# Attention pipeline rescheduled: one per-batch slot timeline replaces the three-way step body, with the norm and shift pieces split and the waits adjusted

A Trainium2 kernel in raw Bass, reviewed for correctness before it was run.

## The reference

~~~python
import numpy as np
import jax
import jax.numpy as jnp
def _softmax(x, axis=-1):
    return jax.nn.softmax(x, axis=axis)
def _gelu(x):
    return jax.nn.gelu(x, approximate=True)
def _silu(x):
    return jax.nn.silu(x)
def _sigmoid(x):
    return jax.nn.sigmoid(x)
def _layernorm(x, axis=-1, eps=1e-05):
    m = jnp.mean(x, axis=axis, keepdims=True)
    v = jnp.var(x, axis=axis, keepdims=True)
    return (x - m) / jnp.sqrt(v + eps)
def _scatter_add(tgt, idx, src, axis=0):
    return tgt.at[idx].add(src)
def _segment_sum(src, seg, n):
    return jax.ops.segment_sum(src, seg, n)
kernel_name = 'mk_hybrid_d1_jaxref_r8_c53c1b'
def setup_inputs(seed: int=0):
    np.random.seed(seed)
    _w = jnp.asarray
    def _L0_attn_a_setup():
        import jax, jax.numpy as jnp
        import numpy as np
        EMBED = 128
        HEADS = 16
        HEAD_DIM = EMBED // HEADS
        key = jax.random.key(seed)
        k1, k2, k3, k4, k5 = jax.random.split(key, 5)
        B, S = (2, 256)
        scale = 1.0 / np.sqrt(EMBED)
        return {'input_tensor': jax.random.normal(k1, (B, S, EMBED), dtype=jnp.float32), 'qkv_weight': jax.random.normal(k2, (3 * EMBED, EMBED), dtype=jnp.float32) * scale, 'qkv_bias': jax.random.normal(k3, (3 * EMBED,), dtype=jnp.float32) * 0.02, 'out_weight': jax.random.normal(k4, (EMBED, EMBED), dtype=jnp.float32) * scale, 'out_bias': jax.random.normal(k5, (EMBED,), dtype=jnp.float32) * 0.02}
    _L0_attn_a_in = _L0_attn_a_setup()
    def _L0_attn_b_setup():
        import jax, jax.numpy as jnp
        import numpy as np
        D = 128
        H = 16
        DH = D // H
        B, N = (4, 128)
        key = jax.random.key(seed)
        k0, k1, k2 = jax.random.split(key, 3)
        x = jax.random.normal(k0, (B, N, D), jnp.float32)
        Wkqv = jax.random.normal(k1, (H, D, 2 * D + DH), jnp.float32) * 0.02
        bkqv = jnp.zeros((H, 2 * D + DH), jnp.float32)
        Wp = jax.random.normal(k2, (D, D), jnp.float32) * 0.02
        bp = jnp.zeros((D,), jnp.float32)
        return {'x': x, 'Wkqv': Wkqv, 'bkqv': bkqv, 'Wp': Wp, 'bp': bp}
    _L0_attn_b_in = _L0_attn_b_setup()
    def _L0_ffn_setup():
        import jax, jax.numpy as jnp
        import numpy as np
        TOP_K = 2
        NUM_EXPERTS = 8
        B, T, H, F = (4, 256, 128, 512)
        key = jax.random.key(seed)
        ks = jax.random.split(key, 6)
        s_in = 1.0 / np.sqrt(H)
        s_ff = 1.0 / np.sqrt(F)
        return {'x': jax.random.normal(ks[0], (B, T, H), dtype=jnp.float32), 'router_w': jax.random.normal(ks[1], (NUM_EXPERTS, H), dtype=jnp.float32) * s_in, 'router_b': jax.random.normal(ks[2], (NUM_EXPERTS,), dtype=jnp.float32) * 0.01, 'gate_w': jax.random.normal(ks[3], (NUM_EXPERTS, F, H), dtype=jnp.float32) * s_in, 'up_w': jax.random.normal(ks[4], (NUM_EXPERTS, F, H), dtype=jnp.float32) * s_in, 'down_w': jax.random.normal(ks[5], (NUM_EXPERTS, H, F), dtype=jnp.float32) * s_ff}
    _L0_ffn_in = _L0_ffn_setup()
    _d = {'L0_attn_a_input_tensor': _L0_attn_a_in['input_tensor'], 'L0_attn_a_qkv_weight': _L0_attn_a_in['qkv_weight'], 'L0_attn_a_qkv_bias': _L0_attn_a_in['qkv_bias'], 'L0_attn_a_out_weight': _L0_attn_a_in['out_weight'], 'L0_attn_a_out_bias': _L0_attn_a_in['out_bias'], 'L0_attn_b_Wkqv': _L0_attn_b_in['Wkqv'], 'L0_attn_b_bkqv': _L0_attn_b_in['bkqv'], 'L0_attn_b_Wp': _L0_attn_b_in['Wp'], 'L0_attn_b_bp': _L0_attn_b_in['bp'], 'L0_ffn_router_w': _L0_ffn_in['router_w'], 'L0_ffn_router_b': _L0_ffn_in['router_b'], 'L0_ffn_gate_w': _L0_ffn_in['gate_w'], 'L0_ffn_up_w': _L0_ffn_in['up_w'], 'L0_ffn_down_w': _L0_ffn_in['down_w']}
    _x0 = _d['L0_attn_a_input_tensor']
    _d['L0_attn_a_input_tensor'] = jax.random.normal(jax.random.fold_in(jax.random.key(seed), 1), (8, 256, 128), dtype=_x0.dtype)
    del _x0
    return _d
def reference(L0_attn_a_input_tensor, L0_attn_a_qkv_weight, L0_attn_a_qkv_bias, L0_attn_a_out_weight, L0_attn_a_out_bias, L0_attn_b_Wkqv, L0_attn_b_bkqv, L0_attn_b_Wp, L0_attn_b_bp, L0_ffn_router_w, L0_ffn_router_b, L0_ffn_gate_w, L0_ffn_up_w, L0_ffn_down_w):
    def _L0_attn_a_ref(input_tensor, qkv_weight, qkv_bias, out_weight, out_bias):
        import jax, jax.numpy as jnp
        import numpy as np
        EMBED = 128
        HEADS = 16
        HEAD_DIM = EMBED // HEADS
        B, S, D = input_tensor.shape
        qkv = jnp.einsum('bsd,ed->bse', input_tensor, qkv_weight) + qkv_bias
        q, k, v = jnp.split(qkv, 3, axis=-1)
        def to_heads(t):
            return t.reshape(B, S, HEADS, HEAD_DIM).transpose(0, 2, 1, 3)
        q, k, v = (to_heads(q), to_heads(k), to_heads(v))
        scores = jnp.einsum('bhqd,bhkd->bhqk', q, k) / jnp.sqrt(jnp.float32(HEAD_DIM))
        probs = jax.nn.softmax(scores, axis=-1)
        attn = jnp.einsum('bhqk,bhkd->bhqd', probs, v)
        attn = attn.transpose(0, 2, 1, 3).reshape(B, S, D)
        out = jnp.einsum('bsd,ed->bse', attn, out_weight) + out_bias
        return out
    def _L0_attn_b_ref(x, Wkqv, bkqv, Wp, bp):
        import jax, jax.numpy as jnp
        import numpy as np
        D = 128
        H = 16
        DH = D // H
        B, N = (4, 128)
        Bm, Nm, Dm = x.shape
        y = jnp.einsum('bnd,hde->bhne', x, Wkqv) + bkqv[None, :, None, :]
        k = y[..., :Dm]
        q = y[..., Dm:2 * Dm]
        v = y[..., 2 * Dm:]
        A = jnp.einsum('bhnd,bhmd->bhnm', q, k) / jnp.sqrt(jnp.float32(Dm))
        mask = jnp.tril(jnp.ones((Nm, Nm), dtype=bool))
        A = jnp.where(mask[None, None], A, -jnp.inf)
        A = jax.nn.softmax(A, axis=-1)
        sa = jnp.einsum('bhnm,bhmd->bnhd', A, v).reshape(Bm, Nm, Dm)
        return sa @ Wp + bp
    def _L0_ffn_ref(x, router_w, router_b, gate_w, up_w, down_w):
        import jax, jax.numpy as jnp
        import numpy as np
        TOP_K = 2
        NUM_EXPERTS = 8
        B, T, H, F = (4, 256, 128, 512)
        logits = jnp.einsum('bth,eh->bte', x, router_w) + router_b
        topv, topi = jax.lax.top_k(logits, TOP_K)
        gates = jax.nn.softmax(topv, axis=-1)
        def body(acc, inputs):
            e, gw, uw, dw = inputs
            w = jnp.sum(gates * (topi == e), axis=-1)
            h = jax.nn.silu(jnp.einsum('bth,fh->btf', x, gw)) * jnp.einsum('bth,fh->btf', x, uw)
            y = jnp.einsum('btf,hf->bth', h, dw)
            return (acc + y * w[..., None], None)
        init = jnp.zeros_like(x)
        xs = (jnp.arange(NUM_EXPERTS), gate_w, up_w, down_w)
        out, _ = jax.lax.scan(body, init, xs)
        return out
    x = L0_attn_a_input_tensor
    x = x + _L0_attn_a_ref(_layernorm(x, axis=-1), L0_attn_a_qkv_weight, L0_attn_a_qkv_bias, L0_attn_a_out_weight, L0_attn_a_out_bias)
    x = x + _L0_ffn_ref(_layernorm(x, axis=-1), L0_ffn_router_w, L0_ffn_router_b, L0_ffn_gate_w, L0_ffn_up_w, L0_ffn_down_w)
    x = x + _L0_attn_b_ref(_layernorm(x, axis=-1), L0_attn_b_Wkqv, L0_attn_b_bkqv, L0_attn_b_Wp, L0_attn_b_bp)
    x = x + _L0_ffn_ref(_layernorm(x, axis=-1), L0_ffn_router_w, L0_ffn_router_b, L0_ffn_gate_w, L0_ffn_up_w, L0_ffn_down_w)
    return x
_drawn_inputs = setup_inputs
def setup_inputs(seed=0):
    import zlib
    import numpy as np
    out = dict(_drawn_inputs(seed))
    spreads = {'L0_attn_b_bkqv': (0.0, 0.1), 'L0_attn_b_bp': (0.0, 0.1)}
    factors = {}
    for name, (base, spread) in spreads.items():
        noise = np.random.default_rng([zlib.crc32(name.encode()), seed]).standard_normal(out[name].shape)
        drawn = base * np.exp(spread * noise) if base else spread * noise
        out[name] = jnp.asarray(drawn.astype(out[name].dtype))
    for name, factor in factors.items():
        out[name] = (out[name] * factor).astype(out[name].dtype)
    return out
~~~

## The kernel before

This version passed the check below.

Parts that the change does not touch are left out, as marked.

~~~python
from contextlib import ExitStack
import concourse.bass as bass
from concourse import mybir
ALU = mybir.AluOpType
ACT = mybir.ActivationFunctionType
AX_X = mybir.AxisListType.X
F32 = mybir.dt.float32
F32R = mybir.dt.float32r
BF16 = mybir.dt.bfloat16
I32 = mybir.dt.int32
U32 = mybir.dt.uint32
P = 128
BATCH, SEQ, D = 8, 256, 128
TOKENS = BATCH * SEQ
TILES = TOKENS // P
CH = SEQ // P
HEADS, DH = 16, 8
GROUPS = 4
QUAD = 32
VCOLS = 16
EXPERTS, TOPK, FF = 8, 2, 512
FCH = FF // P
SLOT_TILES = TILES * TOPK + EXPERTS
RING = 4
LN_EPS = 1e-5
MASKED = -1.0e30
# ... lines 27 to 32 left out
CONST, CONST_COLS = columns(dict(ident=P, ones=P, head=HEADS, group=GROUPS))
MOE_CONST, MOE_COLS = columns(dict(rank=EXPERTS, full=TILES, upto=EXPERTS * EXPERTS, tile_no=SLOT_TILES, row_no=P,
                                   part_no=1, digit=SLOT_TILES, pair_no=TOPK * TILES, pad_row=SLOT_TILES))
def behind(eng, sem, value):
    if isinstance(value, int) and value <= 0:
        return
    eng.wait_ge(sem, value)
def layer_norm_stats(nc, sem, x_res, mean_var, stats, rstd, work):
    moments, std_in, std_out = sem("moments"), sem("std_in"), sem("std_out")
    with nc.Block() as block:
        @block.vector
        def _(dve):
# ... lines 45 to 51 left out
            dve.wait_ge(moments, 2 * TILES)
            dve.tensor_scalar(rstd, mean_var[:, :, 1], LN_EPS, None, ALU.add).then_inc(std_in, 1)
            dve.wait_ge(std_out, 1)
            dve.reciprocal(rstd, rstd)
# ... lines 56 to 68 left out
def attention(nc, kept, causal, x_res, mean_var, rstd, stats, cst, ident, ident_bf, causal_bf, weights, split_w=None):
    scale = float((D if causal else DH) ** -0.5)
    UNITS = HEADS // 2 if causal else 4
    with ExitStack() as ctx:
        tag = "c" if causal else "a"
        def sb(name, shape, dt):
            return ctx.enter_context(nc.sbuf_tensor(f"{tag}_{name}", shape, dt))
        def sem(name):
            return kept.enter_context(nc.semaphore(f"{tag}_{name}"))
        WCOLS = HEADS * P if causal else 2 * GROUPS * 3 * QUAD
        w_hi = sb("w_hi", [P, WCOLS], F32R)
        w_lo = sb("w_lo", [P, WCOLS], F32R)
        V_COLS = P + HEADS if causal else P
# ... lines 82 to 91 left out
        if causal:
            with (nc.sbuf_tensor("c_wqT", [P, HEADS, P], F32) as wqT, nc.sbuf_tensor("c_wkT", [P, HEADS, P], F32) as wkT,
                  nc.sbuf_tensor("c_bq", [P, HEADS], F32) as bq, nc.sbuf_tensor("c_bk", [P, HEADS], F32) as bk,
                  nc.sbuf_tensor("c_bqk", [P, HEADS], F32) as bqk,
                  nc.psum_tensor("c_ps_m", [P, HEADS * P], F32) as ps_m, nc.psum_tensor("c_ps_c", [P, 512], F32) as ps_c):
# ... lines 97 to 128 left out
        else:
            with nc.sbuf_tensor("a_wqk", [P, WCOLS], F32) as wqk:
                def load_all(sp):
                    load(sp)
                    sp.dma_start(wqk[:, :], weights["wqk"]).then_inc(loaded, 16)
                    sp.dma_start(bias[:, 0:2 * GROUPS], weights["bqk"]).then_inc(loaded, 16)
                    gate_w, up_w, big, (gate_in, up_in, down_in), down_w = split_w
                    for w, w_in in ((gate_w, gate_in), (up_w, up_in)):
# ... lines 137 to 148 left out
        TWO = range(2)
        xn = sb("xn", [P, CH, P], F32)
        x_hi = [sb(f"x_hi{p}", [P, SEQ], F32R) for p in TWO]
        x_lo = [sb(f"x_lo{p}", [P, SEQ], F32R) for p in TWO]
        v_st = [sb(f"v_st{p}", [P, CH, HEADS, VCOLS], F32) for p in TWO]
        row_max = [sb(f"row_max{p}", [P, HEADS, CH], F32) for p in TWO]
        shift = [sb(f"shift{p}", [P, HEADS, CH], F32) for p in TWO]
        o_all = [sb(f"o_all{p}", [P, GROUPS, SEQ], F32) for p in TWO]
        r_inv = sb("r_inv", [P, HEADS], F32)
        att = sb("att", [P, HEADS, DH], F32)
        att_t = sb("att_t", [P, P], F32)
        ST_COLS = SEQ + P if causal else 2 * SEQ
        probs = sb("probs", [P, 8, ST_COLS], F32)
        if causal:
            t_hi = [sb(f"t_hi{p}", [P, HEADS, SEQ], F32R) for p in TWO]
            t_lo = [sb(f"t_lo{p}", [P, HEADS, SEQ], F32R) for p in TWO]
            neg_max = sb("neg_max", [HEADS, SEQ], F32R)
            u_row = [sb(f"u_row{p}", [P, CH, HEADS], F32) for p in TWO]
            pick = sb("pick", [HEADS, HEADS], F32R)
            m_row = sb("m_row", [P, HEADS, CH], F32)
        else:
            q_st = [sb(f"q_st{p}", [P, GROUPS, SEQ], F32R) for p in TWO]
            k_all = sb("k_all", [P, GROUPS, SEQ], F32)
            k_st = [sb(f"k_st{p}", [P, HEADS, SEQ], F32R) for p in TWO]
        def bank(name, n=1):
            return ctx.enter_context(nc.psum_tensor(f"{tag}_{name}", [P, 512 * n], F32))
# ... lines 175 to 179 left out
        consts_set = sem("consts_set")
        xn_ready, xt_done, xhi_ready, xlo_ready = sem("xn_ready"), sem("xt_done"), sem("xhi_ready"), sem("xlo_ready")
        v_done, v_ready, bias_added = sem("v_done"), sem("v_ready"), sem("bias_added")
        proj_done, proj_hi, proj_lo = sem("proj_done"), sem("proj_hi"), sem("proj_lo")
        s_done, max_done, shift_ready, shift_t_done, shift_set = (
            sem("s_done"), sem("max_done"), sem("shift_ready"), sem("shift_t_done"), sem("shift_set"))
        st_done, exp_done, o_done, o_kept = sem("st_done"), sem("exp_done"), sem("o_done"), sem("o_kept")
        ot_done, rinv_done, att_done, att_t_done, att_t_kept, out_done, res_done = (
            sem("ot_done"), sem("rinv_done"), sem("att_done"), sem("att_t_done"), sem("att_t_kept"),
            sem("out_done"), sem("res_done"))
        if causal:
            m_done, cut_begun, cut_done = sem("m_done"), sem("cut_begun"), sem("cut_done")
        else:
            k_spread, split_hi, split_lo = sem("k_spread"), sem("split_hi"), sem("split_lo")
        probs_ready = cut_done if causal else exp_done
        N_CONST = 6 if causal else 9
        SLOTS = 22
        UNIT_SLOT, SPREAD_SLOT, ST_SLOT, S_SLOT, AV_SLOT = 2, 3, 3, 6, 8
        END_SLOTS = {7: (0, 0), 9: (0, 1), 11: (0, 2), 13: (1, 0), 15: (1, 1), 17: (1, 2)}
        SPLIT_SLOTS = {10: 0, 16: 1}
        def pipeline(pieces, Fori):
            def step(i, parity, head, middle, tail):
                for s in range(SLOTS):
                    if head and s == 0:
                        pieces["norm"](i, parity)
                    if middle and s == 1:
                        pieces["shift"](i - 1, 1 - parity)
                    if head and s == 1:
                        pieces["v"](i, parity)
                    if head and 0 <= s - UNIT_SLOT < UNITS:
                        pieces["project"](i, parity, s - UNIT_SLOT)
                    if middle and 0 <= s - ST_SLOT < HEADS:
                        pieces["shifted"](i - 1, 1 - parity, s - ST_SLOT)
                    if head and not causal and 0 <= s - SPREAD_SLOT < HEADS // 2:
                        for h in range(2 * (s - SPREAD_SLOT), 2 * (s - SPREAD_SLOT) + 2):
                            pieces["spread_k"](i, parity, h)
                    if head and 0 <= s - S_SLOT < HEADS:
                        pieces["scores"](i, parity, s - S_SLOT)
                    if middle and s >= AV_SLOT and (s - AV_SLOT) % 4 == 0 and (s - AV_SLOT) // 4 < GROUPS:
                        pieces["values"](i - 1, 1 - parity, (s - AV_SLOT) // 4)
                    if tail and s in END_SLOTS:
                        pieces["end"](i - 2, parity, *END_SLOTS[s], i if head else None)
                    if head and not causal and s in SPLIT_SLOTS:
                        pieces["split"](i, SPLIT_SLOTS[s])
            step(0, 0, True, False, False)
            step(1, 1, True, True, False)
            with Fori(0, BATCH // 2 - 1) as pair:
                step(2 * pair + 2, 0, True, True, True)
                step(2 * pair + 3, 1, True, True, True)
            step(BATCH, 0, False, True, True)
            step(BATCH + 1, 1, False, False, True)
        def nothing(*_):
            pass
        with nc.Block() as block:
            @block.gpsimd
            def _(pool):
                for p in TWO:
                    pool.memset(v_st[p][:, :, :, DH:DH + 1], 1.0).then_inc(consts_set, 1)
                    pool.memset(v_st[p][:, :, :, DH + 1:VCOLS], 0.0).then_inc(consts_set, 1)
                def norm(b, p):
                    pool.wait_ge(xn_ready, b + 1)
                    for c in range(CH):
                        pool.tensor_tensor(x_res[:, b * CH + c, :], x_res[:, b * CH + c, :], bo[:, :],
                                           ALU.add).then_inc(bias_added, 1)
                def spread_k(b, p, h):
                    behind(pool, st_done, HEADS * (b - 1))
                    pool.wait_ge(proj_lo, b * UNITS + h // 8 + 1)
                    mask = cst("group")[0:3 * QUAD, h % 4:h % 4 + 1].to_broadcast([3 * QUAD, SEQ])
                    pool.tensor_tensor(k_st[p][0:3 * QUAD, h, :], k_all[0:3 * QUAD, h // 4, :], mask, ALU.mult
                                       ).then_inc(k_spread, 1)
                def split(i, n):
                    pool.wait_ge(split_hi, 2 * i + n + 1)
                    hi, lo = split_w[n]
                    pool.tensor_tensor(lo[:, i, :], lo[:, i, :].bitcast(F32), hi[:, i, :].bitcast(F32),
                                       ALU.subtract).then_inc(split_lo, 1)
                def shifted(b, p, h):
                    if causal:
                        pool.wait_ge(exp_done, HEADS * b + h + 1)
                        pool.sem_inc(cut_begun, 1)
                        slot, at = (h - h % 2) % 8, (0, SEQ)[h % 2]
                        diag = probs[:, slot:slot + 2, at:at + P]
                        pool.affine_select(out=diag, in_=diag, compare_op=ALU.is_ge, fill=0.0, base=0,
                                           pattern=[[0, 2], [1, P]], channel_multiplier=-1).then_inc(cut_done, 1)
                pipeline(dict(norm=norm, v=nothing, project=nothing, spread_k=spread_k, scores=nothing, split=split,
                              shifted=shifted, values=nothing, end=nothing, shift=nothing), pool.Fori)
            @block.scalar
            def _(act):
                def norm(b, p):
                    act.wait_ge(xt_done, b + 1)
                    behind(act, st_done, HEADS * (b - 1))
                    act.copy(x_hi[p][:, :], ps_p[1][:, 0:SEQ]).then_inc(xhi_ready, 1)
                def project(b, p, u):
                    act.wait_ge(proj_done, b * UNITS + u + 1)
                    if not causal and u < 2:
                        behind(act, k_spread, HEADS * b)
                    for r in range(2):
                        src = ps_p[u % 2][:, r * SEQ:(r + 1) * SEQ]
# ... lines 277 to 279 left out
                        elif u < 2:
                            dst, n, col = k_all[0:3 * QUAD, 2 * u + r, :].bitcast(F32R), 3 * QUAD, GROUPS + 2 * u + r
                        else:
                            dst, n, col = q_st[p][0:3 * QUAD, 2 * (u - 2) + r, :], 3 * QUAD, 2 * (u - 2) + r
                        last = act.activation(dst, src[0:n, :], ACT.Identity, bias=bias[0:n, col:col + 1])
                    last.then_inc(proj_hi, 1)
                def shifted(b, p, h):
                    n = HEADS * b + h
                    act.wait_ge(st_done, n + 1)
                    behind(act, o_done, GROUPS * b + h // 4 - 1)
                    if causal:
                        slot, width = (h - h % 2) % 8, (SEQ, P)[h % 2]
                        at = (0, SEQ)[h % 2]
                        act.activation(probs[:, slot:slot + 2, at:at + width],
                                       ps_st[h % 2][:, 0:2 * width].rearrange("p (n q) -> p n q", q=width),
                                       ACT.Exp, scale=scale).then_inc(exp_done, 1)
                    else:
                        act.activation(probs[:, h % 8, :], ps_st[h % 2][:, 0:ST_COLS], ACT.Exp, scale=scale
                                       ).then_inc(exp_done, 1)
                def shift_(b, p):
                    if not causal:
                        act.wait_ge(shift_set, 2 * b + 1)
                        for g in range(2, GROUPS):
                            last = act.copy(q_st[p][3 * QUAD:3 * QUAD + HEADS, g, :], ps_o[0:HEADS, 0:SEQ])
                        last.then_inc(shift_set, 1)
                def split(i, n):
                    hi, lo = split_w[n]
                    act.wait_ge(split_w[2], 3 * 16)
                    act.copy(hi[:, i, :], lo[:, i, :].bitcast(F32)).then_inc(split_hi, 1)
                def values(b, p, g):
                    act.wait_ge(o_done, GROUPS * b + g + 1)
                    act.copy(o_all[p][:, g, :], ps_o[:, 0:SEQ]).then_inc(o_kept, 1)
                def end(b, p, c, part, _):
                    if part == 1:
                        act.wait_ge(att_t_done, CH * b + c + 1)
                        act.copy(att_t[:, :], ps_x[:, 0:P]).then_inc(att_t_kept, 1)
                pipeline(dict(norm=norm, v=nothing, project=project, spread_k=nothing, scores=nothing, split=split,
                              shifted=shifted, values=values, end=end, shift=shift_), act.Fori)
            @block.vector
            def _(dve):
                dve.memset(ps_o[:, :], 0.0).then_inc(consts_set, 1)
                if causal:
                    dve.tensor_copy(pick[:, :], ident[0:HEADS, 0:HEADS]).then_inc(consts_set, 1)
                else:
                    for p in TWO:
                        dve.memset(q_st[p][3 * QUAD:P, :, :].bitcast(F32), 0.0).then_inc(consts_set, 1)
                        dve.tensor_copy(k_st[p][3 * QUAD:P, :, :],
                                        cst("head")[3 * QUAD:P, :].unsqueeze(2).to_broadcast([QUAD, HEADS, SEQ])
                                        ).then_inc(consts_set, 1)
                def norm(b, p):
                    behind(dve, xt_done, b)
                    for c in range(CH):
                        t = b * CH + c
                        mean = mean_var[:, t:t + 1, 0] if isinstance(t, int) else mean_var[:, bass.ds(t, 1), 0]
                        scl = rstd[:, t:t + 1] if isinstance(t, int) else rstd[:, bass.ds(t, 1)]
                        last = dve.tensor_scalar(xn[:, c, :], x_res[:, t, :], mean, scl, ALU.subtract, ALU.mult)
                    last.then_inc(xn_ready, 1)
                    dve.wait_ge(xhi_ready, b + 1)
                    dve.tensor_tensor(x_lo[p][:, :], ps_p[1][:, 0:SEQ], x_hi[p][:, :].bitcast(F32),
                                      ALU.subtract).then_inc(xlo_ready, 1)
                def v(b, p):
                    dve.wait_ge(v_done, b + 1)
                    for c in range(CH):
                        last = dve.tensor_tensor(v_st[p][:, c, :, 0:DH],
                                                 ps_x[:, c * V_COLS:c * V_COLS + P].rearrange("p (h d) -> p h d", d=DH),
                                                 bv[:, :].rearrange("p (h d) -> p h d", d=DH), ALU.add)
                    if causal:
                        for c in range(CH):
                            at = c * V_COLS + P
                            last = dve.tensor_tensor(u_row[p][:, c, :], ps_x[:, at:at + HEADS], u_bias[:, :], ALU.add)
                    last.then_inc(v_ready, 1)
                def project(b, p, u):
                    dve.wait_ge(proj_hi, b * UNITS + u + 1)
                    for r in range(2):
                        src = ps_p[u % 2][:, r * SEQ:(r + 1) * SEQ]
# ... lines 355 to 357 left out
                        elif u < 2:
                            a, z, col = 2 * QUAD, 3 * QUAD, GROUPS + 2 * u + r
                            hi = k_all[a:z, 2 * u + r, :].bitcast(F32R)
                            lo = hi
                        else:
                            a, z, col = QUAD, 2 * QUAD, 2 * (u - 2) + r
                            hi = q_st[p][a:z, 2 * (u - 2) + r, :]
# ... lines 365 to 367 left out
                    last.then_inc(proj_lo, 1)
                def scores(b, p, h):
                    dve.wait_ge(s_done, HEADS * b + h + 1)
                    if causal:
                        dve.tensor_reduce(row_max[p][:, h, 0:1], ps_s[h % 2][:, 0:P], AX_X, ALU.max)
                        dve.tensor_reduce(row_max[p][:, h, 1:2], ps_s[h % 2][:, P:P + SEQ], AX_X,
                                          ALU.max).then_inc(max_done, 1)
                    else:
                        dve.tensor_reduce(row_max[p][:, h, :], ps_s[h % 2][:, :].rearrange("p (c k) -> p c k", k=SEQ),
                                          AX_X, ALU.max).then_inc(max_done, 1)
                def shift_(b, p):
                    dve.wait_ge(max_done, HEADS * (b + 1))
                    if causal:
                        u = u_row[p][:, :, :].rearrange("p c h -> p h c")
                        dve.tensor_tensor(m_row[:, :, :], row_max[p][:, :, :], u, ALU.add).then_inc(m_done, 1)
                        dve.wait_ge(m_done, b + 1)
                        dve.tensor_tensor(shift[p][:, :, :], u, m_row[:, :, :], ALU.subtract).then_inc(shift_ready, 1)
                    else:
                        dve.tensor_scalar(shift[p][:, :, :], row_max[p][:, :, :], -1.0, None,
                                          ALU.mult).then_inc(shift_ready, 1)
                    dve.wait_ge(shift_t_done, b + 1)
                    if causal:
                        behind(dve, st_done, HEADS * b)
                        dve.tensor_copy(neg_max[:, :], ps_o[0:HEADS, 0:SEQ]).then_inc(shift_set, 1)
                    else:
                        for g in range(2):
                            last = dve.tensor_copy(q_st[p][3 * QUAD:3 * QUAD + HEADS, g, :], ps_o[0:HEADS, 0:SEQ])
                        last.then_inc(shift_set, 1)
                def end(b, p, c, part, _):
                    n = CH * b + c
                    if part == 0:
                        dve.wait_ge(ot_done, n + 1)
                        o = ps_x[:, :].rearrange("p (h r) -> p h r", r=QUAD)
                        dve.reciprocal(r_inv[:, :], o[:, :, DH]).then_inc(rinv_done, 1)
                        dve.wait_ge(rinv_done, n + 1)
                        dve.tensor_tensor(att[:, :, :], o[:, :, 0:DH],
                                          r_inv[:, :].unsqueeze(2).to_broadcast([P, HEADS, DH]), ALU.mult
                                          ).then_inc(att_done, 1)
                    if part == 2:
                        dve.wait_ge(out_done, n + 1)
                        dve.wait_ge(bias_added, n + 1)
                        dve.tensor_tensor(x_res[:, n, :], ps_x[:, 0:P], x_res[:, n, :], ALU.add).then_inc(res_done, 1)
                pipeline(dict(norm=norm, v=v, project=project, spread_k=nothing, scores=scores, split=nothing,
                              shifted=nothing, values=nothing, end=end, shift=shift_), dve.Fori)
            @block.tensor
            def _(pe):
                pe.wait_ge(consts_set, N_CONST)
                def three(out, hi_l, lo_l, hi_r, lo_r, first=True, last=True):
                    pe.matmul(out, hi_l, hi_r, start=first, stop=False)
                    pe.matmul(out, hi_l, lo_r, start=False, stop=False)
                    return pe.matmul(out, lo_l, hi_r, start=False, stop=last)
                def norm(b, p):
                    pe.wait_ge(xn_ready, b + 1)
                    behind(pe, proj_lo, UNITS * b)
                    for c in range(CH):
                        last = pe.transpose(ps_p[1][:, c * P:(c + 1) * P], xn[:, c, :], ident)
                    last.then_inc(xt_done, 1)
                def v(b, p):
                    pe.wait_ge(xlo_ready, b + 1)
                    for c in range(CH):
                        cols = slice(c * P, (c + 1) * P)
                        last = three(ps_x[:, c * V_COLS:(c + 1) * V_COLS], x_hi[p][:, cols], x_lo[p][:, cols],
                                     wv_hi[:, :], wv_lo[:, :])
                    last.then_inc(v_done, 1)
                def project(b, p, u):
                    behind(pe, proj_lo, b * UNITS + u - 1)
                    for r in range(2):
                        if causal:
                            cols, n = slice((2 * u + r) * P, (2 * u + r + 1) * P), P
                        else:
                            g = (GROUPS + 2 * u + r) if u < 2 else 2 * (u - 2) + r
                            cols, n = slice(g * 3 * QUAD, (g + 1) * 3 * QUAD), 3 * QUAD
                        last = three(ps_p[u % 2][0:n, r * SEQ:(r + 1) * SEQ], w_hi[:, cols], w_lo[:, cols],
                                     x_hi[p][:, :], x_lo[p][:, :])
                    last.then_inc(proj_done, 1)
                def scores(b, p, h):
                    behind(pe, max_done, HEADS * b + h - 1)
                    out = ps_s[h % 2]
                    if causal:
                        pe.wait_ge(proj_lo, b * UNITS + h // 2 + 1)
                        pe.matmul(out[:, 0:P], t_hi[p][:, h, 0:P], x_hi[p][:, 0:P], start=True, stop=False)
                        pe.matmul(out[:, 0:P], ident_bf, causal_bf, start=False, stop=True)
                        pe.matmul(out[:, P:P + SEQ], t_hi[p][:, h, P:SEQ], x_hi[p][:, :], start=True, stop=False)
                        last = pe.matmul(out[:, SEQ:SEQ + P], ident_bf, causal_bf, start=False, stop=True)
                    else:
                        pe.wait_ge(proj_lo, b * UNITS + 2 + h // 8 + 1)
                        pe.wait_ge(k_spread, HEADS * b + h + 1)
                        for c in range(CH):
                            last = pe.matmul(out[:, c * SEQ:(c + 1) * SEQ],
                                             q_st[p][0:3 * QUAD, h // 4, c * P:(c + 1) * P], k_st[p][0:3 * QUAD, h, :],
                                             start=True, stop=True)
                    last.then_inc(s_done, 1)
                def shift_(b, p):
                    pe.wait_ge(shift_ready, b + 1)
                    behind(pe, o_kept, GROUPS * b)
                    for c in range(CH):
                        last = pe.transpose(ps_o[0:HEADS, c * P:(c + 1) * P], shift[p][:, :, c], ident)
                    last.then_inc(shift_t_done, 1)
                def shifted(b, p, h):
                    n = HEADS * b + h
                    if h == 0:
                        pe.wait_ge(shift_set, b + 1 if causal else 2 * b + 2)
                    behind(pe, exp_done, n - 1)
                    out = ps_st[h % 2]
                    if causal:
# ... lines 473 to 478 left out
                        for n in range(2):
                            one = pair + n
                            last = pe.matmul(both[:, n, :], pick[:, one:one + 1].to_broadcast([HEADS, P]),
                                             neg_max[:, q], start=False, stop=(n == 1))
                    else:
                        for c in range(CH):
                            last = pe.matmul(out[:, c * SEQ:(c + 1) * SEQ], k_st[p][:, h, c * P:(c + 1) * P],
                                             q_st[p][:, h // 4, :], start=True, stop=True)
                    last.then_inc(st_done, 1)
                def values(b, p, g):
                    n = GROUPS * b + g
                    pe.wait_ge(probs_ready, 4 * (n + 1))
                    pe.wait_ge(v_ready, b + 1)
                    behind(pe, o_kept, n)
                    for c in range(CH):
                        for k in range(4):
                            pr = probs[:, 4 * (g % 2) + k, :]
                            rows = slice(k * QUAD, k * QUAD + VCOLS)
                            if causal and c == 1:
                                out, pr = ps_o[rows, P:SEQ], pr[:, SEQ:SEQ + P]
                            else:
                                out, pr = ps_o[rows, 0:SEQ], pr[:, c * SEQ:(c + 1) * SEQ]
                            last = pe.matmul(out, v_st[p][:, c, 4 * g + k, :], pr, start=(c == 0), stop=(c == CH - 1))
                    last.then_inc(o_done, 1)
                def end(b, p, c, part, i):
                    n = CH * b + c
                    if part == 0:
                        pe.wait_ge(o_kept, GROUPS * (b + 1))
                        if c == 1:
                            pe.wait_ge(res_done, n)
                        elif i is not None:
                            pe.wait_ge(v_ready, i + 1)
                        else:
                            behind(pe, res_done, n)
                        for g in range(GROUPS):
                            last = pe.transpose(ps_x[:, g * P:(g + 1) * P], o_all[p][:, g, c * P:(c + 1) * P], ident)
                        last.then_inc(ot_done, 1)
                    elif part == 1:
                        pe.wait_ge(att_done, n + 1)
                        pe.transpose(ps_x[:, 0:P], att[:, :, :].rearrange("p h d -> p (h d)"), ident).then_inc(att_t_done, 1)
                    else:
                        pe.wait_ge(att_t_kept, n + 1)
                        pe.matmul(ps_x[:, 0:P], att_t[:, :], wo[:, :], start=True, stop=True).then_inc(out_done, 1)
                pipeline(dict(norm=norm, v=v, project=project, spread_k=nothing, scores=scores, split=nothing,
                              shifted=shifted, values=values, end=end, shift=shift_), pe.Fori)
def experts(nc, kept, layer, x_res, mean_var, rstd, stats, cst, ident, ones_bf, below_bf, gate_w, up_w, down_w, router_w,
            router_b, moe_consts, xn_dram, y_dram, rings):
    with ExitStack() as ctx:
        def sb(name, shape, dt):
            return ctx.enter_context(nc.sbuf_tensor(f"m{layer}_{name}", shape, dt))
        def sem(name):
            return kept.enter_context(nc.semaphore(f"m{layer}_{name}"))
        tables = sb("tables", [P, MOE_COLS], F32)
        tables_in = sem("tables_in")
# ... lines 533 to 544 left out
        BEFORE = 16 * layer * (SLOT_TILES // RING)
        shape = [P, TILES, EXPERTS]
        def gather(pool, t):
            pool.indirect_dma_start(out=xs[t % RING][:, :], out_offset=None, in_=xn_dram[:, :],
                                    in_offset=bass.IndirectOffsetOnAxis(ap=src_row[:, t:t + 1], axis=0)
                                    ).then_inc(in_landed[t % RING], 16)
        with ExitStack() as rctx:
            def rb(name, shape, dt):
                return rctx.enter_context(nc.sbuf_tensor(f"m{layer}_{name}", shape, dt))
            PAIRS = TOPK * TILES
# ... lines 555 to 590 left out
            ps_t = [rctx.enter_context(nc.psum_tensor(f"m{layer}_ps_t{i}", [P, 512], F32)) for i in range(4)]
            ps_l = rctx.enter_context(nc.psum_tensor(f"m{layer}_ps_l", [P, 512], F32))
            ps_n = rctx.enter_context(nc.psum_tensor(f"m{layer}_ps_n", [P, 512], F32))
            ps_c = rctx.enter_context(nc.psum_tensor(f"m{layer}_ps_c", [P, 512], F32))
            ps_w = rctx.enter_context(nc.psum_tensor(f"m{layer}_ps_w", [P, 512], F32))
# ... lines 596 to 600 left out
            TPB = 4
            with nc.Block() as block:
# ... lines 603 to 609 left out
                def _(dve):
# ... lines 611 to 646 left out
                    then(dve.tensor_tensor(first_slot[:, :], end_tile[:, :], n_tiles[:, :], ALU.subtract))
                    then(dve.tensor_scalar(first_slot[:, :], first_slot[:, :], float(P), None, ALU.mult))
                    dve.wait_ge(counted, 2)
                    then(dve.tensor_tensor(place[:, :, :], ps_n[:, 0:TILES * EXPERTS].rearrange("p (t e) -> p t e", e=EXPERTS),
# ... lines 651 to 654 left out
                    then(dve.tensor_copy(slot_i[:, :], slot_f[:, :]))
                    then(dve.tensor_scalar(tile_i[:, :], slot_i[:, :], P.bit_length() - 1, None, ALU.arith_shift_right))
                    then(dve.tensor_scalar(in_tile_i[:, :], slot_i[:, :], P - 1, None, ALU.bitwise_and))
                    then(dve.tensor_copy(tile_of[:, :], tile_i[:, :]))
                    then(dve.tensor_copy(in_tile[:, :], in_tile_i[:, :]))
# ... lines 660 to 734 left out
                @block.gpsimd
                def _(pool):
                    pool.wait_ge(tiles_known, 1)
                    pool.tensor_tensor(named[:, :, 1, :], tile_is[:, :, :],
                                       table("pair_no").unsqueeze(2).to_broadcast([P, PAIRS, SLOT_TILES]), ALU.mult
                                       ).then_inc(named_hi, 1)
                    pool.wait_ge(xn_written, 16 * (TILES // TPB))
                    pool.wait_ge(rows_ready, 1)
                    for t in range(RING):
                        gather(pool, t)
        with ExitStack() as ectx:
            def eb(name, shape, dt):
                return ectx.enter_context(nc.sbuf_tensor(f"m{layer}_{name}", shape, dt))
            TWO = range(2)
            HALF = FF // 2
# ... lines 750 to 756 left out
            ps = [ectx.enter_context(nc.psum_tensor(f"m{layer}_ps{i}", [P, 512], F32)) for i in range(8)]
# ... lines 758 to 762 left out
            QUADS = SLOT_TILES // RING
            def quads(step, Fori):
                for j in range(RING):
                    step(0, j)
# ... lines 767 to 771 left out
            with nc.Block() as block:
# ... lines 773 to 839 left out
                def _(dve):
                    def low(t, p):
                        dve.wait_ge(hi_ready, t + 1)
                        dve.tensor_tensor(xs_lo[p][:, :], ps_x[:, 0:P], xs_hi[p][:, :].bitcast(F32),
# ... lines 844 to 878 left out
                @block.gpsimd
                def _(pool):
                    for t in range(SLOT_TILES + 2):
                        if t + RING < SLOT_TILES:
                            pool.wait_ge(t_done, t + 1)
                            gather(pool, t + RING)
                        if t >= 2:
                            pool.wait_ge(y_kept, t - 1)
                            pool.indirect_dma_start(
                                out=y_dram[:, :], out_offset=bass.IndirectOffsetOnAxis(ap=dst_row[:, t - 2:t - 1], axis=0),
                                in_=ys[(t - 2) % RING][:, :], in_offset=None).then_inc(out_landed[(t - 2) % RING], 16)
                @block.sync
                def _(sp):
# ... lines 892 to 898 left out
def hybrid_kernel(nc, ins, out):
    with ExitStack() as ctx:
        def sb(name, shape, dt):
            return ctx.enter_context(nc.sbuf_tensor(name, shape, dt))
        def sem(name):
            return ctx.enter_context(nc.semaphore(name))
# ... lines 905 to 915 left out
        xn_dram = nc.dram_tensor("xn_dram", (TOKENS, D), F32, kind="Internal").ap()
        y_dram = nc.dram_tensor("y_dram", (TOPK * TOKENS + SLOT_TILES * P, D), F32, kind="Internal").ap()
# ... lines 918 to 921 left out
        with nc.sbuf_tensor("to_cast", [P, 2, P], F32) as to_cast:
# ... lines 923 to 952 left out
def constants():
# ... lines 954 to 968 left out
    put(m, MOE_CONST, "digit", np.tile(EXPERTS ** (1 + np.arange(RING)), SLOT_TILES // RING))
# ... lines 970 to 975 left out
def kernel(**inputs):
# ... lines 977 to 1008 left out
    ins = {k: nc.dram_tensor(f"in_{k}", v.shape, mybir.dt.from_np(v.dtype), kind="ExternalInput").ap()
           for k, v in arrays.items()}
    out = nc.dram_tensor("out_x", (TILES * P, D), F32, kind="ExternalOutput").ap()
# ... lines 1012 to 1015 left out
~~~

## The change

The change describes each batch's attention work on a single timeline of slots, and overlays three batches by cutting that timeline into steps of 19 slots (plain) or 20 slots (causal). The normalisation splits into `center`, `norm` and `low`, and the shift into `shift` and `keep_shift`, so that each engine's part sits where its input should be ready. Scores, shifted scores and value products may now run across step boundaries, which shortens the steady step from 22 slots. `spread_k` waits per head instead of per batch, and the first projection gets its own wait on `xlo_ready` because `v` may now come later.

~~~diff
--- before.py
+++ after.py
@@ -192,36 +192,56 @@
         else:
             k_spread, split_hi, split_lo = sem("k_spread"), sem("split_hi"), sem("split_lo")
         probs_ready = cut_done if causal else exp_done
         N_CONST = 6 if causal else 9
-        SLOTS = 22
-        UNIT_SLOT, SPREAD_SLOT, ST_SLOT, S_SLOT, AV_SLOT = 2, 3, 3, 6, 8
-        END_SLOTS = {7: (0, 0), 9: (0, 1), 11: (0, 2), 13: (1, 0), 15: (1, 1), 17: (1, 2)}
-        SPLIT_SLOTS = {10: 0, 16: 1}
+        CENTER, NORM, LOW = 0, 2, 3
+        if causal:
+            STEP, UNIT_AT, V_AT, S_AT = 20, list(range(4, 4 + UNITS)), 4, 7
+        else:
+            STEP, UNIT_AT, V_AT, S_AT = 19, [3, 4, 5, 7], 6, 8
+        SPREAD_AT, SHIFT = 4, S_AT + HEADS + 1
+        ST_AT = SHIFT + 2
+        AV_AT = ST_AT + 4
+        END_AT = 45
+        SPLIT_AT = (12, 17)
         def pipeline(pieces, Fori):
+            def slot(b, p, at, newest):
+                if at == CENTER:
+                    pieces["center"](b, p)
+                if at == NORM:
+                    pieces["norm"](b, p)
+                if at == LOW:
+                    pieces["low"](b, p)
+                if at in UNIT_AT:
+                    pieces["project"](b, p, UNIT_AT.index(at))
+                if at == V_AT:
+                    pieces["v"](b, p)
+                if not causal and 0 <= at - SPREAD_AT < HEADS // 2:
+                    for h in range(2 * (at - SPREAD_AT), 2 * (at - SPREAD_AT) + 2):
+                        pieces["spread_k"](b, p, h)
+                if not causal and at in SPLIT_AT:
+                    pieces["split"](b, SPLIT_AT.index(at))
+                if at == SHIFT:
+                    pieces["shift"](b, p)
+                if at == SHIFT + 1:
+                    pieces["keep_shift"](b, p)
+                if 0 <= at - ST_AT < HEADS:
+                    pieces["shifted"](b, p, at - ST_AT)
+                if 0 <= at - S_AT < HEADS:
+                    pieces["scores"](b, p, at - S_AT)
+                if 0 <= at - AV_AT < 4 * GROUPS and (at - AV_AT) % 4 == 0:
+                    pieces["values"](b, p, (at - AV_AT) // 4)
+                if 0 <= at - END_AT < 6 * CH and (at - END_AT) % 2 == 0:
+                    pieces["end"](b, p, (at - END_AT) // 6, (at - END_AT) % 6 // 2, newest)
             def step(i, parity, head, middle, tail):
-                for s in range(SLOTS):
-                    if head and s == 0:
-                        pieces["norm"](i, parity)
-                    if middle and s == 1:
-                        pieces["shift"](i - 1, 1 - parity)
-                    if head and s == 1:
-                        pieces["v"](i, parity)
-                    if head and 0 <= s - UNIT_SLOT < UNITS:
-                        pieces["project"](i, parity, s - UNIT_SLOT)
-                    if middle and 0 <= s - ST_SLOT < HEADS:
-                        pieces["shifted"](i - 1, 1 - parity, s - ST_SLOT)
-                    if head and not causal and 0 <= s - SPREAD_SLOT < HEADS // 2:
-                        for h in range(2 * (s - SPREAD_SLOT), 2 * (s - SPREAD_SLOT) + 2):
-                            pieces["spread_k"](i, parity, h)
-                    if head and 0 <= s - S_SLOT < HEADS:
-                        pieces["scores"](i, parity, s - S_SLOT)
-                    if middle and s >= AV_SLOT and (s - AV_SLOT) % 4 == 0 and (s - AV_SLOT) // 4 < GROUPS:
-                        pieces["values"](i - 1, 1 - parity, (s - AV_SLOT) // 4)
-                    if tail and s in END_SLOTS:
-                        pieces["end"](i - 2, parity, *END_SLOTS[s], i if head else None)
-                    if head and not causal and s in SPLIT_SLOTS:
-                        pieces["split"](i, SPLIT_SLOTS[s])
+                newest = i if head else None
+                for s in range(STEP):
+                    if tail:
+                        slot(i - 2, parity, 2 * STEP + s, newest)
+                    if middle:
+                        slot(i - 1, 1 - parity, STEP + s, newest)
+                    if head:
+                        slot(i, parity, s, newest)
             step(0, 0, True, False, False)
             step(1, 1, True, True, False)
             with Fori(0, BATCH // 2 - 1) as pair:
                 step(2 * pair + 2, 0, True, True, True)
@@ -235,15 +255,16 @@
             def _(pool):
                 for p in TWO:
                     pool.memset(v_st[p][:, :, :, DH:DH + 1], 1.0).then_inc(consts_set, 1)
                     pool.memset(v_st[p][:, :, :, DH + 1:VCOLS], 0.0).then_inc(consts_set, 1)
-                def norm(b, p):
+                def center(b, p):
                     pool.wait_ge(xn_ready, b + 1)
                     for c in range(CH):
                         pool.tensor_tensor(x_res[:, b * CH + c, :], x_res[:, b * CH + c, :], bo[:, :],
                                            ALU.add).then_inc(bias_added, 1)
                 def spread_k(b, p, h):
-                    behind(pool, st_done, HEADS * (b - 1))
+                    if not isinstance(b, int) or b >= 2:
+                        pool.wait_ge(st_done, HEADS * (b - 2) + h + 1)
                     pool.wait_ge(proj_lo, b * UNITS + h // 8 + 1)
                     mask = cst("group")[0:3 * QUAD, h % 4:h % 4 + 1].to_broadcast([3 * QUAD, SEQ])
                     pool.tensor_tensor(k_st[p][0:3 * QUAD, h, :], k_all[0:3 * QUAD, h // 4, :], mask, ALU.mult
                                        ).then_inc(k_spread, 1)
@@ -259,10 +280,11 @@
                         slot, at = (h - h % 2) % 8, (0, SEQ)[h % 2]
                         diag = probs[:, slot:slot + 2, at:at + P]
                         pool.affine_select(out=diag, in_=diag, compare_op=ALU.is_ge, fill=0.0, base=0,
                                            pattern=[[0, 2], [1, P]], channel_multiplier=-1).then_inc(cut_done, 1)
-                pipeline(dict(norm=norm, v=nothing, project=nothing, spread_k=spread_k, scores=nothing, split=split,
-                              shifted=shifted, values=nothing, end=nothing, shift=nothing), pool.Fori)
+                pipeline(dict(center=center, norm=nothing, low=nothing, v=nothing, project=nothing, spread_k=spread_k,
+                              scores=nothing, split=split, shifted=shifted, values=nothing, end=nothing,
+                              shift=nothing, keep_shift=nothing), pool.Fori)
             @block.scalar
             def _(act):
                 def norm(b, p):
                     act.wait_ge(xt_done, b + 1)
@@ -295,9 +317,9 @@
                                        ACT.Exp, scale=scale).then_inc(exp_done, 1)
                     else:
                         act.activation(probs[:, h % 8, :], ps_st[h % 2][:, 0:ST_COLS], ACT.Exp, scale=scale
                                        ).then_inc(exp_done, 1)
-                def shift_(b, p):
+                def keep_shift(b, p):
                     if not causal:
                         act.wait_ge(shift_set, 2 * b + 1)
                         for g in range(2, GROUPS):
                             last = act.copy(q_st[p][3 * QUAD:3 * QUAD + HEADS, g, :], ps_o[0:HEADS, 0:SEQ])
@@ -312,10 +334,11 @@
                 def end(b, p, c, part, _):
                     if part == 1:
                         act.wait_ge(att_t_done, CH * b + c + 1)
                         act.copy(att_t[:, :], ps_x[:, 0:P]).then_inc(att_t_kept, 1)
-                pipeline(dict(norm=norm, v=nothing, project=project, spread_k=nothing, scores=nothing, split=split,
-                              shifted=shifted, values=values, end=end, shift=shift_), act.Fori)
+                pipeline(dict(center=nothing, norm=norm, low=nothing, v=nothing, project=project, spread_k=nothing,
+                              scores=nothing, split=split, shifted=shifted, values=values, end=end,
+                              shift=nothing, keep_shift=keep_shift), act.Fori)
             @block.vector
             def _(dve):
                 dve.memset(ps_o[:, :], 0.0).then_inc(consts_set, 1)
                 if causal:
@@ -325,16 +348,17 @@
                         dve.memset(q_st[p][3 * QUAD:P, :, :].bitcast(F32), 0.0).then_inc(consts_set, 1)
                         dve.tensor_copy(k_st[p][3 * QUAD:P, :, :],
                                         cst("head")[3 * QUAD:P, :].unsqueeze(2).to_broadcast([QUAD, HEADS, SEQ])
                                         ).then_inc(consts_set, 1)
-                def norm(b, p):
+                def center(b, p):
                     behind(dve, xt_done, b)
                     for c in range(CH):
                         t = b * CH + c
                         mean = mean_var[:, t:t + 1, 0] if isinstance(t, int) else mean_var[:, bass.ds(t, 1), 0]
                         scl = rstd[:, t:t + 1] if isinstance(t, int) else rstd[:, bass.ds(t, 1)]
                         last = dve.tensor_scalar(xn[:, c, :], x_res[:, t, :], mean, scl, ALU.subtract, ALU.mult)
                     last.then_inc(xn_ready, 1)
+                def low(b, p):
                     dve.wait_ge(xhi_ready, b + 1)
                     dve.tensor_tensor(x_lo[p][:, :], ps_p[1][:, 0:SEQ], x_hi[p][:, :].bitcast(F32),
                                       ALU.subtract).then_inc(xlo_ready, 1)
                 def v(b, p):
@@ -384,8 +408,9 @@
                         dve.tensor_tensor(shift[p][:, :, :], u, m_row[:, :, :], ALU.subtract).then_inc(shift_ready, 1)
                     else:
                         dve.tensor_scalar(shift[p][:, :, :], row_max[p][:, :, :], -1.0, None,
                                           ALU.mult).then_inc(shift_ready, 1)
+                def keep_shift(b, p):
                     dve.wait_ge(shift_t_done, b + 1)
                     if causal:
                         behind(dve, st_done, HEADS * b)
                         dve.tensor_copy(neg_max[:, :], ps_o[0:HEADS, 0:SEQ]).then_inc(shift_set, 1)
@@ -406,10 +431,11 @@
                     if part == 2:
                         dve.wait_ge(out_done, n + 1)
                         dve.wait_ge(bias_added, n + 1)
                         dve.tensor_tensor(x_res[:, n, :], ps_x[:, 0:P], x_res[:, n, :], ALU.add).then_inc(res_done, 1)
-                pipeline(dict(norm=norm, v=v, project=project, spread_k=nothing, scores=scores, split=nothing,
-                              shifted=nothing, values=nothing, end=end, shift=shift_), dve.Fori)
+                pipeline(dict(center=center, norm=nothing, low=low, v=v, project=project, spread_k=nothing,
+                              scores=scores, split=nothing, shifted=nothing, values=nothing, end=end,
+                              shift=shift_, keep_shift=keep_shift), dve.Fori)
             @block.tensor
             def _(pe):
                 pe.wait_ge(consts_set, N_CONST)
                 def three(out, hi_l, lo_l, hi_r, lo_r, first=True, last=True):
@@ -430,8 +456,10 @@
                                      wv_hi[:, :], wv_lo[:, :])
                     last.then_inc(v_done, 1)
                 def project(b, p, u):
                     behind(pe, proj_lo, b * UNITS + u - 1)
+                    if u == 0:
+                        pe.wait_ge(xlo_ready, b + 1)
                     for r in range(2):
                         if causal:
                             cols, n = slice((2 * u + r) * P, (2 * u + r + 1) * P), P
                         else:
@@ -518,10 +546,11 @@
                         pe.transpose(ps_x[:, 0:P], att[:, :, :].rearrange("p h d -> p (h d)"), ident).then_inc(att_t_done, 1)
                     else:
                         pe.wait_ge(att_t_kept, n + 1)
                         pe.matmul(ps_x[:, 0:P], att_t[:, :], wo[:, :], start=True, stop=True).then_inc(out_done, 1)
-                pipeline(dict(norm=norm, v=v, project=project, spread_k=nothing, scores=scores, split=nothing,
-                              shifted=shifted, values=values, end=end, shift=shift_), pe.Fori)
+                pipeline(dict(center=nothing, norm=norm, low=nothing, v=v, project=project, spread_k=nothing,
+                              scores=scores, split=nothing, shifted=shifted, values=values, end=end,
+                              shift=shift_, keep_shift=nothing), pe.Fori)
 def experts(nc, kept, layer, x_res, mean_var, rstd, stats, cst, ident, ones_bf, below_bf, gate_w, up_w, down_w, router_w,
             router_b, moe_consts, xn_dram, y_dram, rings):
     with ExitStack() as ctx:
         def sb(name, shape, dt):
~~~

## The check

The check is the build for the chip, then a run in the instruction-level simulator with its race detector on. The run must end, and the outputs must be finite and agree with the reference within bounds. The ways it can end:

A. it passes
B. a data race: two accesses to the same memory (SBUF, PSUM or DRAM) that nothing orders, a PSUM bank conflict among them
C. a semaphore race: a wait that different increments can meet, or an increment or clear that is not ordered with a wait and can change what the wait sees
D. deadlock or hang: instructions wait on each other for ever, whether the build finds the cycle, the simulator stops, or the run times out
E. NaN or inf turns up in an output or on the way
F. wrong values: finite, but they differ from the reference by more than the check allows
G. a read of memory that was never written or still holds another tile's data, or an access out of bounds
H. the build refuses the kernel: no space, an operand or instruction that the hardware rules do not allow, or a check of the builder such as low-precision accumulation
I. the chip stops the program with an error

## The review, before the run

**Schedule in numbers, plain attention.** `STEP` is 19 and `S_AT` is 8. `SHIFT` is therefore 25, `ST_AT` 27 and `AV_AT` 31. `shifted` head h sits at slot 27+h, so head 15 is at 42. The tail of step i starts at `2 * STEP` = 38, so heads 11 to 15 of batch i-2 fall at s = 0 to 4 of step i. Within a slot the order is tail, middle, head.

**Least trusted place: ACT's `norm`, unchanged, against the new order on PE.**
- ACT runs `norm(i)` at s=2. It still has `behind(act, st_done, HEADS * (b - 1))` before the `x_hi` copy that raises `xhi_ready`.
- For b=2 that needs `st_done` >= 16, which is every `shifted` head of batch 0.
- PE raises `st_done` once per head. Head 13 is at s=2, head 14 at s=3 and head 15 at s=4.
- At s=3, after head 14, PE reaches `project(2, 0)`, since `UNIT_AT[0]` is 3. It meets the new `pe.wait_ge(xlo_ready, b + 1)`, a wait for 3.
- The third `xlo_ready` comes from DVE `low(2)`, which waits for `xhi_ready` >= 3. Only ACT `norm(2)` raises that.

The cycle is closed. PE waits for DVE, DVE waits for ACT, and ACT waits for a sixteenth `st_done`. PE would issue that sixteenth matmul one slot later in its own in-order stream, so `st_done` stops at 15. No other instruction shown raises it for the plain layer.

Batches 0 and 1 escape because `behind` drops values that are <= 0. The first trip of `Fori` has a register value and emits the wait. In the old schedule all of batch i-2's `shifted` heads were in step i-1 (slots 3 to 18 of 22), so the same wait was already satisfied.

**Causal attention.** `STEP` is 20 and `ST_AT` is 26, so head 15 is at 41, which is s=1 of the tail. PE issues it before `norm` at s=2 and `project` at s=4. The cycle does not arise there, but the plain layer runs first.

**Checked and found sound before that point:**
- `k_st[p]`: `spread_k` waits for `HEADS * (b - 2) + h + 1`, exactly the last reader of that head two batches back.
- `k_all`: ACT's `behind(act, k_spread, HEADS * b)` covers all spreads of the previous batch.
- `ps_p[1]`: PE `norm` waits for `proj_lo`. The wait in `project` u=0 puts both readers of the transpose ahead of u=1's write.
- `x_hi`, `x_lo`: `xlo_ready` follows `xhi_ready`, so one wait orders both for `project` and `v`.
- `xn`: `center` waits for `xt_done` >= b, so the previous transposes have read it.
- `ps_x`: `v` is at s=6 and the first `end` piece at s=7, with `v_ready` >= i+1. The next `v` follows DVE's later `xlo_ready`.
- `ps_o`: the last `values` of batch i-2 is at s=5 and the next `shift` at s=6, guarded by `o_kept`. `keep_shift` precedes `values` through `shift_set`, `st_done` and `exp_done`.
- `shift_set`: DVE and ACT still alternate, and ACT waits for `2 * b + 1`.
- `probs`: ACT's `o_done` wait for heads 12 to 15 needs two `values`, at slots 31 and 35, both earlier.
- Steps 0 and 1, walked through slot by slot, drain.
- Every engine's dictionary has all thirteen keys. `END_AT` = 45 gives slots 45 to 55, inside 57. `SPLIT_AT` lies inside the head.
- Arithmetic, shapes and dtypes are untouched, so numerics and the build carry little risk.

The simulator should stop in the first layer, at the first trip of the loop, with PE, ACT and DVE all waiting. No unordered access was found earlier.

Chances: A 3%, B 2%, C 1%, D 92%, E 0.5%, F 0.5%, G 0.5%, H 0.5%, I 0%.

Forecast: D.

## The result

The version deadlocked.

~~~text
DeadlockException: Deadlock detected!
simulate(): machine quiescent with 20 timeline(s) still parked — deadlock:
  core 0 I-1180: parked on SemWait { wait: SyncWait { sync_type: semaphore, id: 125, ant_name: Some("a_xhi_ready"), wait_mode: sem_ge_reg, wait_value: None, wait_reg: Some("DVE_tmp_1177") }, receive_overhead_ns: 7 }
  core 0 I-1880: parked on DeviceAcquire { device: Engine { engine: PE, component: WAIT_STAGE }, role: OTHER, parts: DeviceParts { mask: 65535, mode: 0 } }
  core 0 I-1880: parked on SemWait { wait: SyncWait { sync_type: semaphore, id: 126, ant_name: Some("a_xlo_ready"), wait_mode: sem_ge_reg, wait_value: None, wait_reg: Some("PE_tmp_1854") }, receive_overhead_ns: 29 }
  core 0 I-1881: parked on DeviceAcquire { device: Engine { engine: PE, component: WAIT_STAGE }, role: OTHER, parts: DeviceParts { mask: 65535, mode: 0 } }
  core 0 I-1882: parked on DeviceAcquire { device: Engine { engine: PE, component: WAIT_STAGE }, role: OTHER, parts: DeviceParts { mask: 65535, mode: 0 } }
  core 0 I-1883: parked on DeviceAcquire { device: Engine { engine: PE, component: WAIT_STAGE }, role: OTHER, parts: DeviceParts { mask: 65535, mode: 0 } }
  core 0 I-1884: parked on DeviceAcquire { device: Engine { engine: PE, component: WAIT_STAGE }, role: OTHER, parts: DeviceParts { mask: 65535, mode: 0 } }
  core 0 I-1885: parked on DeviceAcquire { device: Engine { engine: PE, component: WAIT_STAGE }, role: OTHER, parts: DeviceParts { mask: 65535, mode: 0 } }
  core 0 I-1887: parked on DeviceAcquire { device: Engine { engine: PE, component: WAIT_STAGE }, role: OTHER, parts: DeviceParts { mask: 65535, mode: 0 } }
  core 0 I-2663: parked on SemWait { wait: SyncWait { sync_type: semaphore, id: 97, ant_name: Some("barrier_Pool_Activation_PE_DVE_SP_release"), wait_mode: sem_ge_imm, wait_value: Some(1), wait_reg: None }, receive_overhead_ns: 0 }
  core 0 I-278: parked on SemWait { wait: SyncWait { sync_type: semaphore, id: 132, ant_name: Some("a_proj_lo"), wait_mode: sem_ge_reg, wait_value: None, wait_reg: Some("Pool_tmp_275") }, receive_overhead_ns: 35 }
  core 0 I-280: parked on DeviceAcquire { device: Engine { engine: Pool, component: WAIT_STAGE }, role: OTHER, parts: DeviceParts { mask: 65535, mode: 0 } }
  core 0 I-619: parked on SemWait { wait: SyncWait { sync_type: semaphore, id: 138, ant_name: Some("a_st_done"), wait_mode: sem_ge_reg, wait_value: None, wait_reg: Some("Activation_tmp_616") }, receive_overhead_ns: 8 }
[cut]
~~~

## The repair

A later version passed the same check. Against the failing version:

~~~diff
--- before.py
+++ after.py
@@ -282,19 +282,20 @@
                         pool.affine_select(out=diag, in_=diag, compare_op=ALU.is_ge, fill=0.0, base=0,
                                            pattern=[[0, 2], [1, P]], channel_multiplier=-1).then_inc(cut_done, 1)
                 pipeline(dict(center=center, norm=nothing, low=nothing, v=nothing, project=nothing, spread_k=spread_k,
                               scores=nothing, split=split, shifted=shifted, values=nothing, end=nothing,
                               shift=nothing, keep_shift=nothing), pool.Fori)
             @block.scalar
             def _(act):
                 def norm(b, p):
                     act.wait_ge(xt_done, b + 1)
-                    behind(act, st_done, HEADS * (b - 1))
+                    if causal:
+                        behind(act, st_done, HEADS * (b - 1))
                     act.copy(x_hi[p][:, :], ps_p[1][:, 0:SEQ]).then_inc(xhi_ready, 1)
                 def project(b, p, u):
                     act.wait_ge(proj_done, b * UNITS + u + 1)
                     if not causal and u < 2:
                         behind(act, k_spread, HEADS * b)
                     for r in range(2):
                         src = ps_p[u % 2][:, r * SEQ:(r + 1) * SEQ]
                         if causal:
                             h = 2 * u + r
~~~

## Why

The fault is a wait kept from the old schedule: ACT's `norm` still has `behind(act, st_done, HEADS * (b - 1))` before its copy. In the plain layer the new timeline places that wait before the work it depends on.

**Code order.** `STEP` is 19 and `ST_AT` is 27, so `shifted` head h of a batch is at slot 27+h. Slots from 38 on belong to the tail, so heads 11 to 15 of batch i-2 fall at s = 0 to 4 of step i. Within a slot the order is tail, middle, head. Take the first trip of `Fori`, i = 2:

- ACT: at s=2 it does `shifted(0, 13)`, then `norm(2)`. That wait needs `st_done` >= 16.
- PE: at s=2 it does `shifted(0, 13)` and the transposes of `norm(2)`. At s=3 come `shifted(0, 14)` and `scores(1, 14)`, then `project(2, 0)` with its new `pe.wait_ge(xlo_ready, b + 1)`, a wait for 3. `shifted(0, 15)` is at s=4, behind it.
- DVE: at s=3 `low(2)` waits for `xhi_ready` >= 3 before it can raise `xlo_ready`.

PE has raised `st_done` 15 times when it stops. The sixteenth is queued behind its own wait. That wait needs DVE, DVE needs ACT's copy into `x_hi`, and ACT needs the sixteenth. Batches 0 and 1 pass because `behind` drops values of 0 or less.

The tool message fits. DVE is parked on `a_xhi_ready`, PE on `a_xlo_ready` and Activation on `a_st_done`. Pool is parked on `a_proj_lo`, a bystander: `spread_k` needs a projection that PE has not issued. These four are `sem_ge_reg` waits, as a loop variable gives. The values are not printed, so the first trip comes from the count.

The old schedule ran all sixteen heads at slots 3 to 18 of the previous step, so the same wait came after its producer.

**Repair.** The whole repair is `if causal:` in front of that `behind`. ACT's plain `norm` then waits only for `xt_done`, which PE raises at s=2, and the ring opens. The rest of the change is untouched.

It is a cure, because the plain layer did not need the wait for safety:

- `x_hi[p]`: in the plain branches shown it is read by PE's `v` and `project` and by DVE's `low`. PE runs those two for batch b-2 before the transposes that raise `xt_done` for b. `low(b-2)` is ordered by PE's `xlo_ready` wait.
- `q_st[p]`: `shifted(b-2, h)` still reads it up to s=4. ACT overwrites it in units 2 and 3, after `proj_done`. PE issues those units at s=5 and s=7, behind head 15.
- `k_st[p]`: `spread_k` has its own per-head `st_done` wait.

The run with the race detector passed, which agrees. The `q_st` ordering now rests on PE issuing units 2 and 3 (the last two entries of `UNIT_AT`) after the last `shifted` head.

The causal layer keeps the wait. Its `scores` read `x_hi` directly, and whether `shifted` does lies in omitted lines. There `STEP` is 20 and `ST_AT` is 26, so head 15 is at s=1, before `norm` at s=2. No ring forms, and the repaired version passed with it.

The new PE wait on `xlo_ready` is another link of the ring but is not the mistake. Without it `project(2, 0)` would read `x_hi` and `x_lo` with nothing ordering it after their writes (not run).

Moving `norm` alone past the last `shifted` slot would not help by the count: PE's `project` u=0 at s=3 would then wait for an `xlo_ready` that needs transposes queued behind it (not run).

## On a chip

Yes, a chip would hang as well: each engine runs its own in-order stream and all three waits are real semaphore waits, so nothing can raise them. The Trainium skill's "Debugging Trainium Hangs" lists an unsatisfiable set of semaphore waits as a cause of hangs, and its "TensorE: Matmul & The Clock Gate" says matmuls stay in program order, so PE would not bring the later head forward. No chip run is shown.

## The review in hindsight

The review was right in letter and cause. The deciding step was placing `shifted` heads 11 to 15 at s = 0 to 4 and comparing them with fixed points of the same step: ACT's `norm` at s=2 and PE's `project` at s=3. That gave "so `st_done` stops at 15", and the three waits it named are among those the tool printed.

It also asked why batches 0 and 1 and the causal layer escape, which ties the fault to the plain layer's numbers rather than to the wait in general.

One gap bears on the repair. The list of sound buffers omits `q_st[p]`, which `shifted` of batch i-2 still reads at s=4 while `project` of batch i is due to refill it. The suspect wait happened to cover that too, so a review proposing its removal would have needed the `UNIT_AT` order to show it safe.

## What to carry to other kernels

When a software pipeline is rescheduled so that a stage crosses a step boundary, recompute every retained cross-batch wait: find the slot of the last increment it needs and the slot of the wait on each engine. A wait for "all of batch b-2" that was already met can become a wait for work queued behind its own dependents. Before removing such a wait, list every buffer it orders and name the line that orders each one afterwards; the same wait may still be needed in another branch.
